# A change to a kernel

A Trainium2 kernel in raw Bass. Each change is traced through the code before it is run; then its result is given, and at the end why.

## The inputs

The reference program's inputs, by name, type and shape:

~~~text
x: float32 [1, 256, 1024]
ctx_4096: float32 [1, 4096, 1024]
L0_xattn_Wq: float32 [1024, 1024]
L0_xattn_bq: float32 [1024]
L0_xattn_Wk: float32 [1024, 1024]
L0_xattn_bk: float32 [1024]
L0_attn_Wq_down: float32 [1024, 128]
L0_attn_Wq_up: float32 [128, 1024]
L0_attn_Wq_rope: float32 [1024, 8192]
L0_attn_Wkv_down: float32 [1024, 128]
L0_attn_Wk_up: float32 [128, 1024]
L0_attn_Wv_up: float32 [128, 1024]
L0_attn_Wk_rope: float32 [1024, 64]
L0_attn_Wo: float32 [1024, 1024]
L0_ffn_W1: float32 [4096, 1024]
L0_ffn_b1: float32 [4096]
L0_ffn_W2: float32 [1024, 4096]
L0_ffn_b2: float32 [1024]
~~~

## The kernel

This version passes the check below. Parts that the changes do not touch are left out, as marked.

~~~python
import math
from contextlib import ExitStack
import concourse.bass as bass
from concourse import mybir
ALU = mybir.AluOpType
ACT = mybir.ActivationFunctionType
AX = mybir.AxisListType
F32 = mybir.dt.float32
F32R = mybir.dt.float32r
BF16 = mybir.dt.bfloat16
F16 = mybir.dt.float16
RMAX = bass.bass_isa.ReduceOp.max
# ... lines 13 to 21 left out
ROPE, HEAD, NHEADS, LATENT = 64, 8, 128, 128
GROUP = 4
SLOTS = 3
class Chain:
    def __init__(self, eng, sem, base=0):
        self.eng, self.sem, self.base, self.n = eng, sem, base, 0
    def __call__(self, ins):
        self.n += 1
        ins.then_inc(self.sem, 1)
        self.eng.wait_ge(self.sem, self.base + self.n)
# ... lines 32 to 38 left out
def build(nc, x, ctx_in, Wq, bq, Wk, bk, Wqd, Wqu, Wqr, Wkvd, Wku, Wvu, Wkr, Wo, W1, b1, W2, b2, out):
    _, T, D = x.shape
    _, S, _ = ctx_in.shape
    F = W1.shape[0]
    QT, KT = T // P, D // P
    NCTX = S // HALF
    NF = F // P
    NG = NHEADS // GROUP
    GC = GROUP * ROPE
    assert T == 256 and D == 1024 and QT == 2 and KT == 8 and NCTX == 8 and NF == 32 and NG == 32
# ... lines 49 to 54 left out
    rope_t = Wqr.rearrange("(k p) n -> p k n", p=P)
    wo_t = Wo.rearrange("(k p) n -> p k n", p=P)
    w1_n = W1.rearrange("(n p) d -> n p d", p=P)
# ... lines 58 to 61 left out
    with top:
        def sb(scope, name, shape, dt=F32):
            return scope.enter_context(nc.sbuf_tensor(name, shape, dt))
        def sem(name):
            return top.enter_context(nc.semaphore(name))
        bank = [top.enter_context(nc.psum_tensor(f"bank{i}", [P, HALF], F32)) for i in range(8)]
        ring = [sb(top, f"ring{i}", [P, CH * D]) for i in range(2)]
        xr = sb(top, "xr", [P, QT, D])
        ident = sb(top, "ident", [P, P])
        zero = sb(top, "zero", [P, HALF], F32R)
        bqc, bkc, b2c = (sb(top, n, [P, KT]) for n in ("bqc", "bkc", "b2c"))
        b1rows = sb(top, "b1rows", [NF, P])
        b1c = sb(top, "b1c", [P, NF])
        stats = sb(top, "stats", [P, QT, 2, 6])
        mv = sb(top, "mv", [P, QT, 2])
        exp_table = sb(top, "exp_table", [P, 1])
        lnv = sb(top, "lnv", [P, 8, QT])
        act_all = sb(top, "act_all", [P, 4, KT, T], F32R)
        act_h = [act_all[:, i, :, :] for i in range(2)]
        act_l = [act_all[:, 2 + i, :, :] for i in range(2)]
        am1 = sb(top, "am1", [P, NF])
        am2 = sb(top, "am2", [P, KT * CH])
        ring_ready = [sem(f"ring_ready{i}") for i in range(2)]
        in_x = [sem(f"in_x{t}") for t in range(QT)]
        in_bias, in_down, in_up = sem("in_bias"), sem("in_down"), sem("in_up")
        consts = sem("consts")
        ln_chain, ln_var, ln_sqrt, ln_y = sem("ln_chain"), sem("ln_var"), sem("ln_sqrt"), sem("ln_y")
        out_done = sem("out_done")
        def raw(i, t=CH):
# ... lines 91 to 102 stand in the diff
            act.activation(exp_table[:, :], value, ACT.Exp)
        LN_LINKS = 8
        def layernorm_stats(dve, n, t):
            link = Chain(dve, ln_chain, (n * QT + t) * LN_LINKS)
            for j in range(2):
                link(dve.bn_stats(stats[:, t, j, :], xr[:, t, j * HALF:(j + 1) * HALF]))
            link(dve.bn_aggr(mv[:, t, :], stats[:, t, :, :]))
            dve.tensor_scalar_add(lnv[:, 0, t:t + 1], mv[:, t, 1:2], EPS).then_inc(ln_var, 1)
        def layernorm_root(act, n, t):
            act.wait_ge(ln_var, n * QT + t + 1)
            act.activation(lnv[:, 1, t:t + 1], lnv[:, 0, t:t + 1], ACT.Sqrt).then_inc(ln_sqrt, 1)
        def layernorm_factor(dve, n, t):
            link = Chain(dve, ln_chain, (n * QT + t) * LN_LINKS + 3)
            var, root, r, rr, w, v, rstd = (lnv[:, i, t:t + 1] for i in range(7))
            dve.wait_ge(ln_sqrt, n * QT + t + 1)
            link(dve.reciprocal(r, root))
            link(dve.tensor_tensor(rr, r, r, ALU.mult))
            dve.wait_ge(ln_var, n * QT + t + 1)
            link(dve.tensor_tensor(w, rr, var, ALU.mult))
            link(dve.tensor_scalar(v, w, -0.5, 1.5, ALU.mult, ALU.add))
# ... lines 123 to 137 left out
        with xs:
# ... lines 139 to 158 left out
            IN_Q, IN_SCORES, IN_ATTEND = 8, 3, 2
# ... lines 160 to 166 left out
            def w1_rows(n):
                return w1_n[ds(n, 1)].rearrange("a p d -> p (a d)")
# ... lines 169 to 174 left out
            with nc.Block() as block:
                @block.sync
                def _(sp):
                    for t in range(QT):
                        sp.dma_start(xr[:, t, :], x_t[:, t, :]).then_inc(in_x[t], 16)
                    for c in range(2):
                        load(sp, c, raw(c), wq_t[:, CH * c:CH * c + CH, :])
                    for c in range(2):
                        sp.wait_ge(tb_ready, YT + KT * (c + 1))
                        load(sp, c, raw(c), wk_t[:, CH * c:CH * c + CH, :])
                        load_panel(sp, c, c, w1_n[c])
                    for c in range(2):
                        if c:
                            for q in range(4, IN_Q):
                                load_panel(sp, q, q % 2, w1_n[q])
                        sp.wait_ge(wk_dve, 2 * (c + 1))
                        sp.wait_ge(wk_pool, 2 * (c + 1))
                        load(sp, c, raw(c), ctx_t[c])
                        if not c:
                            for q in (2, 3):
                                load_panel(sp, q, q % 2, w1_n[q])
# ... lines 196 to 218 left out
                def _(pe):
# ... lines 220 to 228 left out
                    landed(pe, 0, USE_WQ)
# ... lines 230 to 233 left out
                    landed(pe, 1, USE_WQ)
# ... lines 235 to 271 left out
                def _(act):
# ... lines 273 to 278 left out
                    def high(u, dst):
                        act.wait_ge(tb_ready, u + 1)
                        act.activation(dst, bank[u % 4][:, :], ACT.Copy).then_inc(tb_hi, 1)
                    def high_q(r):
                        act.wait_ge(ob_ready, r + 1)
                        act.activation(act_h[1][:, r, :], bank[4 + r % 4][:, 0:T], ACT.Identity,
                                       bias=bqc[:, r:r + 1]).then_inc(ob_hi, 1)
                    def high_wk(c):
                        landed(act, c, USE_WK)
                        act.wait_ge(ob_ready, CH * (c + 1))
                        for j in range(CH):
                            act.activation(nat_h(c)[:, j, :], raw(c)[:, j, :], ACT.Copy).then_inc(wk_hi, 1)
# ... lines 291 to 295 left out
                    act.activation(bk_h[:, :], bkc[:, :], ACT.Copy).then_inc(bk_split, 1)
                    for k in range(KT):
                        high(YT + KT + k, WT_h[1][:, k, :])
                        if k % 2:
                            high_q(k // 2)
                    high_wk(0)
                    for r in range(CH, KT):
                        high_q(r)
                    high_wk(1)
                    for i in range(KT):
                        v = KT + i
                        act.wait_ge(ob_ready, v + 1)
                        act.activation(act_h[0][:, i, :], bank[4 + v % 4][:, 0:T], ACT.Copy).then_inc(ob_hi, 1)
                @block.vector
                def _(dve):
# ... lines 311 to 322 left out
                    def low_q(r):
                        dve.wait_ge(ob_hi, r + 1)
                        dve.scalar_tensor_tensor(out=act_l[1][:, r, :], in0=bank[4 + r % 4][:, 0:T],
                                                 scalar=bqc[:, r:r + 1], in1=f32(act_h[1][:, r, :]),
                                                 op0=ALU.add, op1=ALU.subtract).then_inc(ob_lo, 1)
# ... lines 328 to 341 left out
                    for k in range(KT):
                        low(YT + KT + k, WT_l[1][:, k, :], WT_h[1][:, k, :])
                        if k % 2:
                            low_q(k // 2)
                    low_wk(0)
                    for r in range(CH, KT):
                        low_q(r)
# ... lines 349 to 364 left out
            def high_rows(act, b, n):
                landed(act, b, n)
                for j in range(CH):
                    act.activation(nat_h(b)[:, j, :], raw(b)[:, j, :], ACT.Copy).then_inc(n_hi, 1)
            def low_rows(eng, c1, b, js, done):
                for j in js:
                    eng.wait_ge(n_hi, c1 * CH + (j + 1))
                    eng.tensor_tensor(nat_l(b)[:, j, :], raw(b)[:, j, :], f32(nat_h(b)[:, j, :]), ALU.subtract).then_inc(done, 1)
# ... lines 373 to 375 left out
            with nc.Block() as block:
                @block.sync
                def _(sp):
# ... lines 379 to 384 left out
                    with sp.Fori(0, NCTX // 2 - 1) as i:
                        for b in range(2):
                            load_panels(i, b, (0, 1))
                            sp.wait_ge(sb_ready, i * (2 * KT) + KT * (b + 1))
                            load(sp, b, raw(b), ctx_t[ds(i * 2 + (b + 2), 1)].rearrange("a p t d -> p (a t) d"))
                            load_panels(i, b, (2,))
                    for b in range(2):
                        load_panels(NCTX // 2 - 1, b, (0, 1))
                        sp.wait_ge(sb_ready, KT * (NCTX - 1 + b))
                        load(sp, b, raw(b), ctx_t[b])
                        load_panels(NCTX // 2 - 1, b, (2,))
                @block.tensor
                def _(pe):
# ... lines 398 to 403 left out
                    def step(c, b, n_next, ahead):
                        if ahead:
                            landed(pe, 1 - b, n_next)
# ... lines 407 to 421 left out
                    landed(pe, 0, USE_SCORES)
# ... lines 423 to 432 left out
                def _(act):
                    act.sem_inc(s_out, SBANKS)
                    def high(b, k, count):
                        act.wait_ge(sb_ready, count)
                        act.activation(WT_h[b][:, k, :], bank[k % 4][:, :], ACT.Copy).then_inc(sb_hi, 1)
# ... lines 438 to 494 left out
            down_kr = ring[1][:, KT * GC:KT * GC + KT * P].rearrange("p (k n) -> p k n", k=KT)
            down_q = ring[0][:, KT * GC:2 * KT * GC].rearrange("p (k n) -> p k n", k=KT)
            at = ExitStack()
            with at:
# ... lines 499 to 507 left out
                with nc.Block() as block:
                    @block.sync
                    def _(sp):
# ... lines 511 to 516 left out
                        with sp.Fori(0, NCTX // 2 - 1) as i:
                            for b in range(2):
# ... lines 519 to 521 left out
                                load(sp, b, raw(b), ctx_t[ds(i * 2 + (b + 2), 1)].rearrange("a p t d -> p (a t) d"))
                        for b in range(2):
# ... lines 524 to 526 left out
                            load(sp, b, rope_raw(b), rope_t[:, :, b * GC:(b + 1) * GC])
# ... lines 528 to 531 left out
                    def _(pe):
# ... lines 533 to 545 left out
                        def step(c, b, ahead, end=False):
# ... lines 547 to 553 left out
                            for t, q in order:
                                if q == 0 and t < 2:
                                    pe.wait_ge(n_dve, c * 2 + (t + 1))
                                elif q == 0:
# ... lines 558 to 574 left out
                    def _(act):
# ... lines 576 to 580 left out
                        def turned(c1, b):
                            for h in range(2):
                                act.wait_ge(pt_ready, c1 * 2 + (2 + h + 1))
                                act.activation(pt_h[b][:, 2 * h:2 * h + 2, :].rearrange("p t q -> p (t q)"),
                                               bank[2 * b + h][:, :], ACT.Copy).then_inc(pt_hi, 1)
# ... lines 586 to 599 left out
                    def _(dve):
                        dve.sem_inc(pt_lo, 2)
                        def low_p(c1, b):
                            for h in range(2):
                                dve.wait_ge(pt_hi, c1 * 2 + (h + 1))
                                dve.tensor_tensor(pt_l[b][:, 2 * h:2 * h + 2, :].rearrange("p t q -> p (t q)"),
                                                  bank[2 * b + h][:, :],
                                                  f32(pt_h[b][:, 2 * h:2 * h + 2, :].rearrange("p t q -> p (t q)")),
                                                  ALU.subtract).then_inc(pt_lo, 1)
# ... lines 609 to 613 left out
                        def chunk(i, b):
                            c = i * 2 + b
                            low_rows(dve, c, b, (0, 1), n_dve)
                            low_p(c, b)
                            maxima(i, b)
                        low_p(0, 0)
# ... lines 620 to 656 left out
        with ml:
# ... lines 658 to 668 left out
            def by_head(ap):
                return ap.rearrange("p (n d) -> p n d", d=HEAD)
            con_h = [act_h[1], ring[0][:, KT * GC:2 * KT * GC].bitcast(F32R).rearrange("p (k q) -> p k q", k=KT)]
            con_l = [act_l[1], ring[1][:, KT * GC:2 * KT * GC].bitcast(F32R).rearrange("p (k q) -> p k q", k=KT)]
            HT = P // HEAD
            opv_dram = nc.dram_tensor("opv", [NG, P, T], F32, kind="Internal").ap()
            content_dram = [nc.dram_tensor(f"content_{n}", [KT, SLOTS * P, T], F32, kind="Internal").ap() for n in "qk"]
            yt_ready, yt_hi, yt_lo = sem("yt_ready"), sem("yt_hi"), sem("yt_lo")
            d_hi, d_lo = sem("d_hi"), sem("d_lo")
            e_ready, e_out, kr_hi, kr_lo, k_spread = sem("e_ready"), sem("e_out"), sem("kr_hi"), sem("kr_lo"), sem("k_spread")
            v_ready, v_hi, v_lo = sem("v_ready"), sem("v_hi"), sem("v_lo")
            con_ready, con_hi, con_lo = sem("con_ready"), sem("con_hi"), sem("con_lo")
            stored = [sem(f"stored{u}") for u in range(KT // 2)]
            def store_content(sp, u, i):
                tiles = slice(2 * u, 2 * u + 2)
                for s in range(SLOTS):
                    part = con_l if s == 2 - i else con_h
                    sp.dma_start(content_dram[i][tiles, s * P:(s + 1) * P, :].rearrange("t p q -> p t q"),
                                 f32(part[i][:, tiles, :])).then_inc(stored[u], 16)
            w_hi, w_hi2, w_lo = sem("w_hi"), sem("w_hi2"), sem("w_lo")
# ... lines 689 to 700 stand in the diff
                pool.wait_ge(w_hi2, g + 1)
                pool.tensor_tensor(half_of(l, 1), half_of(r, 1), f32(half_of(h, 1)), ALU.subtract).then_inc(w_lo, 1)
            SHIFT = 10.0 * math.log(2.0)
            filled, cleared, perm = sem("filled"), sem("cleared"), sem("perm")
            with ExitStack() as pr, nc.Block() as block:
                downs = (down_kr, down_q[:, :, 0:P], down_q[:, :, P:2 * P])
                down_h = sb(pr, "down_h", [P, KT, 3 * P], F32R)
                down_l = sb(pr, "down_l", [P, KT, 3 * P], F32R)
                up_q, up_k, up_v = (sb(pr, n, [P, D]) for n in ("up_q", "up_k", "up_v"))
                by_dim = [sb(pr, f"by_dim_{n}", [P, KT, HEAD, HT]) for n in "qk"]
                cq, ckv = sb(pr, "cq", [P, T]), sb(pr, "ckv", [P, T])
                @block.sync
                def _(sp):
                    for dst, w in ((up_q, Wqu), (up_k, Wku), (up_v, Wvu)):
                        sp.dma_start(dst[:, :], w).then_inc(in_up, 16)
                    sp.wait_ge(kr_hi, 2)
                    for b in range(QBUF):
                        sp.dma_start(f32(kmix[0:ROPE, b * GROUP:(b + 1) * GROUP, :]),
                                     f32(krope[0:ROPE, 1, :]).unsqueeze(1).to_broadcast([ROPE, GROUP, T])).then_inc(k_spread, 16)
                    for i in range(2):
                        sp.wait_ge(con_lo, i + 1)
                        store_content(sp, 0, i)
# ... lines 723 to 737 left out
                def _(pe):
# ... lines 739 to 749 left out
                    for u in range(KT // 2):
                        for i, c in enumerate((cq, ckv)):
# ... lines 752 to 755 left out
                            elif n == 2:
# ... lines 757 to 766 left out
                def _(act):
                    layernorm_root(act, 1, 1)
                    act.wait_ge(in_down, 64)
                    for i in range(3):
                        act.activation(down_h[:, :, i * P:(i + 1) * P], downs[i], ACT.Copy).then_inc(d_hi, 1)
                    for kk in range(KT // 2):
                        act.wait_ge(yt_ready, kk + 1)
                        act.activation(act_h[0][:, 2 * kk:2 * kk + 2, :].rearrange("p k q -> p (k q)"),
                                       bank[kk][:, :], ACT.Copy).then_inc(yt_hi, 1)
                    act.wait_ge(in_up, 48)
                    for dst, w in zip(by_dim, (up_q, up_k)):
                        act.activation(dst[:, :, :, :], w[:, :].rearrange("p (t h d) -> p t d h", h=HT, d=HEAD), ACT.Copy).then_inc(perm, 1)
                    load_exp(act, ident[:, 0:1])
                    act.wait_ge(e_ready, 1)
                    for s, rows in enumerate((slice(ROPE, P), slice(0, ROPE))):
                        act.activation(krope[rows, s, :], bank[6][rows, 0:T], ACT.Copy).then_inc(kr_hi, 1)
                    for i, dst in enumerate((cq, ckv)):
                        act.wait_ge(e_ready, i + 2)
                        act.activation(dst[:, :], bank[4 + i][:, 0:T], ACT.Copy).then_inc(e_out, 1)
                    high_w(act, 0)
                    for n in range(KT):
                        u, i = n // 2, n % 2
                        act.wait_ge(con_ready, n + 1)
                        act.activation(con_h[i][:, 2 * u:2 * u + 2, :].rearrange("p k q -> p (k q)"),
                                       bank[4 + n % 4][:, :], ACT.Copy).then_inc(con_hi, 1)
                    for kt in range(QT):
                        for h in range(2):
                            act.wait_ge(v_ready, 2 * kt + h + 1)
                            act.activation(value_part(kt, h, 0), by_head(bank[2 * kt + h][:, :]), ACT.Copy).then_inc(v_hi, 1)
# ... lines 796 to 839 left out
            w1_ready, w1_max = sem("w1_ready"), sem("w1_max")
# ... lines 841 to 860 left out
            def combine(dve, tile, op):
# ... lines 862 to 865 left out
                elif op == 1:
                    dve.wait_ge(o_sum, tile * 3 + 1)
                    dve.tensor_tensor(o, o, part(tile, 2), ALU.add).then_inc(o_sum, 1)
                elif op == 2:
# ... lines 870 to 873 left out
            def ot_high(act, kk):
                act.activation(act_h[1][:, 2 * kk:2 * kk + 2, :], oT[:, 2 * kk:2 * kk + 2, :], ACT.Copy).then_inc(ot_hi, 1)
            def ot_low(dve, kk):
                dve.wait_ge(ot_hi, kk + 1)
                pair = slice(2 * kk, 2 * kk + 2)
                dve.tensor_tensor(act_l[1][:, pair, :], oT[:, pair, :], f32(act_h[1][:, pair, :]), ALU.subtract).then_inc(ot_lo, 1)
            FIRST = -2
            def valid(g):
                return 0 <= g < NG
            with ExitStack() as hd, nc.Block() as block:
                for buffers, p in ((wh, "h"), (wl, "l")):
                    buffers.append(sb(hd, f"w{p}1", [P, KT, GC], F32R))
                qrope = [sb(hd, f"qrope{i}", [P, GROUP, T], F32R) for i in range(QBUF)]
                w1p = sb(hd, "w1p", [P, D])
                LATE = IN_Q + NCTX
                ph, pl = ([sb(hd, f"p{n}{i}", [P, GROUP, QT, T], F16) for i in range(2)] for n in "hl")
                pv_parts = [sb(hd, "pv_parts", [P, 4, T]), rows_q]
                @block.sync
                def _(sp):
                    def content(g):
                        b = g % QBUF
                        if g % 8 == 0:
                            sp.wait_ge(stored[g // 8], 2 * SLOTS * 16)
                        if g >= QBUF:
                            sp.wait_ge(st_ready, (g - QBUF + 1) * GROUP)
                        own = slice(b * GROUP, (b + 1) * GROUP)
                        columns = slice((g % 4) * GROUP * T, (g % 4 + 1) * GROUP * T)
                        for dst, i in ((qmix[b], 0), (kmix[:, own, :], 1)):
                            src = content_dram[i][g // 4].rearrange("(r h) q -> r (h q)", h=HT)
                            sp.dma_start(f32(dst[ROPE:ROPE + SLOTS * HEAD, :, :]).rearrange("p h q -> p (h q)"),
                                         src[:, columns]).then_inc(mix_ready[b], 16)
                    def duplicate(g, pair):
                        b = g % QBUF
                        sp.wait_ge(q_hi, g * GROUP + 2 * pair + 2)
                        for s in range(2):
# ... lines 909 to 918 stand in the diff
                        if valid(g + 2):
                            content(g + 2)
                        if valid(g - 4):
# ... lines 922 to 933 stand in the diff
                    def rope_q(g, pair, k0):
                        if not valid(g):
                            return
                        b = g % 2
                        if k0 % 4 == 0:
                            pe.wait_ge(w_lo, g * 2 + k0 // 4 + 1)
                        if k0 == 0 and g:
                            pe.wait_ge(q_lo, (g - 1) * GROUP + 2 * (pair + 1))
                        for k in (k0, k0 + 1):
                            last = product(pe, bank[pair][:, 0:T],
                                           (wh[b][:, k, pair * P:(pair + 1) * P], wl[b][:, k, pair * P:(pair + 1) * P]),
                                           (act_h[0][:, k, :], act_l[0][:, k, :]), k == 0, k == KT - 1)
                        if k == KT - 1:
                            last.then_inc(q_ready, 1)
                    def scores_q(g, h):
                        if not valid(g):
                            return
                        b, n = g % QBUF, g * GROUP + h
                        if h == 0:
                            pe.wait_ge(mix_ready[b], (g // QBUF + 1) * 2 * 16)
                        if h % 2 == 0:
                            pe.wait_ge(dup_ready[b][h // 2], (g // QBUF + 1) * 2 * 16)
                        if n >= 2:
                            pe.wait_ge(nm_ready, n - 1)
                        for t in range(QT):
                            last = pe.matmul(bank[3 + h % 2][:, t * T:(t + 1) * T], qmix[b][0:96, h, t * P:(t + 1) * P],
                                             kmix[0:96, b * GROUP + h, :], start=True, stop=True)
                        last.then_inc(mx_ready, 1)
                    def turn_max(g):
                        if not valid(g):
# ... lines 964 to 970 left out
                    def scores_k(g, h):
                        if not valid(g):
                            return
                        b, n = g % QBUF, g * GROUP + h
                        if h == 0:
                            pe.wait_ge(m_row, g + 1)
                        if h % 2 == 0:
                            pe.wait_ge(q_lo, n + 2)
                        if n >= 2:
                            pe.wait_ge(p_lo, n - 1)
                        for kt in range(QT):
                            o = bank[5 + h % 2][:, kt * T:(kt + 1) * T]
                            keys = slice(kt * P, (kt + 1) * P)
                            pe.matmul(o, krope[:, h % 2, keys], qrope[b][:, h, :], start=True, stop=False)
                            last = pe.matmul(o, kmix[0:100, b * GROUP + h, keys], qmix[b][0:100, h, :], start=False, stop=True)
                        last.then_inc(st_ready, 1)
                    def attend(g):
                        if not valid(g):
                            return
                        if g == 0:
                            pe.wait_ge(val_ready, 2 * QT)
                        else:
                            pe.wait_ge(o_staged, g)
                        pe.wait_ge(p_lo, (g + 1) * GROUP)
                        steps = [(kt, p) for kt in range(QT) for p in (ph, pl)]
                        for kt, p in steps:
                            for h in range(GROUP):
                                last = pe.matmul(bank[7][h * VW:(h + 1) * VW, 0:T], V16[:, kt, g * GROUP + h, :],
                                                 p[g % 2][:, h, kt, :], start=(kt, p) == steps[0], stop=(kt, p) == steps[-1],
                                                 skip_group_check=True)
                        last.then_inc(pv_ready, 1)
# ... lines 1002 to 1031 stand in the diff
                        if valid(g):
                            if g >= 2:
                                act.wait_ge(q_ready, (g - 1) * 2)
                            high_w(act, g)
                    def high_q(g, pair):
                        if not valid(g):
                            return
                        act.wait_ge(q_ready, g * 2 + pair + 1)
                        for s in range(2):
                            r = slice(s * ROPE, (s + 1) * ROPE)
                            act.activation(qrope[g % QBUF][r, 2 * pair + s, :], bank[pair][r, 0:T], ACT.Copy).then_inc(q_hi, 1)
                    def max_rows(g):
                        if not valid(g):
                            return
                        act.wait_ge(nt_ready, g + 1)
                        act.activation(qmix[g % QBUF][96:100, :, :],
                                       bank[2][0:GROUP, 0:T].unsqueeze(1).to_broadcast([GROUP, GROUP, T]), ACT.Copy,
                                       bias=SHIFT / RSQRT).then_inc(m_row, 1)
                    def exps(g, h):
                        if not valid(g):
                            return
                        n = g * GROUP + h
                        act.wait_ge(st_ready, n + 1)
                        act.activation(bank[5 + h % 2][:, :], bank[5 + h % 2][:, :], ACT.Exp, scale=RSQRT).then_inc(ex_ready, 1)
                    def high_p(g, h):
                        if not valid(g):
                            return
                        n = g * GROUP + h
                        act.wait_ge(ex_ready, n + 1)
                        if g >= 2:
# ... lines 1062 to 1080 stand in the diff
                                ot_high(act, kk)
                    act.wait_ge(o_norm, NG // 4 - 2)
                    ot_high(act, KT // 2 - 2)
                @block.vector
                def _(dve):
                    def maxima(g, h):
                        if valid(g):
                            dve.wait_ge(mx_ready, g * GROUP + h + 1)
                            dve.tensor_reduce(nmax[g % 2][:, :, h:h + 1], bank[3 + h % 2][:, :].rearrange("p (t k) -> p t k", t=QT),
                                              axis=AX.X, op=ALU.max, negate=True).then_inc(nm_ready, 1)
                    def low_q(g, pair):
                        if not valid(g):
                            return
                        dve.wait_ge(q_hi, g * GROUP + 2 * (pair + 1))
                        for s in range(2):
                            h = 2 * pair + s
                            own, other = slice(s * ROPE, (s + 1) * ROPE), slice((1 - s) * ROPE, (2 - s) * ROPE)
                            dve.tensor_tensor(qrope[g % QBUF][other, h, :], bank[pair][own, 0:T], f32(qrope[g % QBUF][own, h, :]),
                                              ALU.subtract).then_inc(q_lo, 1)
                    def low_p(g, h):
                        if valid(g):
                            dve.wait_ge(p_hi, g * GROUP + h + 1)
                            dve.tensor_tensor(pl[g % 2][:, h, :, :].rearrange("p k q -> p (k q)"), bank[5 + h % 2][:, :],
                                              ph[g % 2][:, h, :, :].rearrange("p k q -> p (k q)"), ALU.subtract).then_inc(p_lo, 1)
                    def maximum_w1(n):
                        dve.wait_ge(w1_ready, (n - LATE) * 16 + 16)
                        dve.tensor_reduce(am1[:, n:n + 1], w1p[:, :], axis=AX.X, op=ALU.max,
                                          apply_absolute_value=True).then_inc(w1_max, 1)
                    def combine_next(g):
                        if g >= 8:
# ... lines 1111 to 1127 stand in the diff
                        if g == NG - 2:
                            for kk in range(KT // 2 - 2):
                                ot_low(dve, kk)
                    stage_outputs(dve, NG - 1)
                    for op in range(4):
                        combine(dve, NG // 4 - 2, op)
                    ot_low(dve, KT // 2 - 2)
                @block.gpsimd
                def _(pool):
                    def values():
                        for kt in range(QT):
                            for h in range(2):
                                r = by_head(vrest[:, kt, h * HALF:(h + 1) * HALF])
                                pool.tensor_copy(value_part(kt, h, 1), r).then_inc(val_mid, 1)
                                pool.wait_ge(val_mid, 2 * kt + h + 1)
                                pool.tensor_tensor(value_part(kt, h, 2), r, value_part(kt, h, 1), ALU.subtract).then_inc(val_ready, 1)
                    for g in range(FIRST, NG):
                        if valid(g + 3):
                            if g + 3 >= 2:
                                pool.wait_ge(q_ready, (g + 2) * 2)
                            split_w(pool, g + 3)
                        if g == FIRST + 1:
                            values()
        ff = ExitStack()
        with ff:
# ... lines 1153 to 1176 left out
            with nc.Block() as block:
                @block.sync
                def _(sp):
                    for g in range(NG - 3, NG):
                        load_outputs(sp, g)
                    for c in range(2):
                        sp.wait_ge(wo_dve, DVE_ROWS * (c + 1))
                        sp.wait_ge(wo_pool, (CH - DVE_ROWS) * (c + 1))
                        load(sp, c, raw(c), w1_t[c])
                    with sp.Fori(0, NW1 // 2 - 1) as i:
                        for b in range(2):
                            sp.wait_ge(hb_ready, i * (2 * KT) + KT * (b + 1))
                            load(sp, b, raw(b), w1_t[ds(i * 2 + (b + 2), 1)].rearrange("a p j n -> p (a j) n"))
                    for b in range(2):
                        sp.wait_ge(hb_ready, KT * (NW1 - 1 + b))
                        load(sp, b, raw(b), w2_t[:, CH * b:CH * b + CH, 0:D])
                @block.tensor
                def _(pe):
                    pe.sem_inc(hp_ready, CH)
                    pe.wait_ge(o_staged, NG)
# ... lines 1197 to 1213 left out
                    def first_step():
                        for k in range(KT):
# ... lines 1216 to 1225 left out
                            elif k >= 2:
# ... lines 1227 to 1269 left out
                def _(act):
                    def scale_rows(b, n, j, inverse):
                        if j == 0:
                            landed(act, b, n)
                        act.activation(raw(b)[:, j, :], raw(b)[:, j, :], ACT.Copy, scale=inverse).then_inc(t_ready, 1)
                    def high(c1, b, k):
                        act.wait_ge(b_ready, c1 * KT + (4 + k + 1))
                        act.activation(W_h[b][:, k, :], rnd[k % 4][:, :], ACT.Copy).then_inc(b_hi, 1)
# ... lines 1278 to 1283 left out
                    def step(c, b, n2, inverse, first=False, tiles=TILES_AT):
                        act.wait_ge(hp_ready, c * CH + CH)
                        for k in range(KT):
                            high(c + 1, 1 - b, k)
                            for j in (SCALE_AT_FIRST if first else SCALE_AT)[k]:
                                scale_rows(b, n2, j, inverse(j))
                            for j in tiles[k]:
                                if j == 0 and not first:
                                    act.wait_ge(r_max, c * CH - (CH - 1))
                                biased(c, b, j)
                    for c in range(2):
                        for j in range(CH):
                            if j == 0:
                                landed(act, c, USE_WO)
                            act.activation(WO_h[c][:, j, :], raw(c)[:, j, :], ACT.Copy).then_inc(wo_hi, 1)
                    act.wait_ge(o_norm, NG // 4)
# ... lines 1300 to 1307 left out
                    for kk in range(KT // 2):
                        act.wait_ge(y3_ready, kk + 1)
                        pair = slice(2 * kk, 2 * kk + 2)
                        act.activation(absy[:, pair, :].rearrange("p k q -> p (k q)"), bank[4 + kk][:, :], ACT.Abs).then_inc(ab1, 1)
                        act.activation(yT[:, pair, :].rearrange("p k q -> p (k q)"), bank[4 + kk][:, :], ACT.Copy).then_inc(y3_out, 1)
# ... lines 1313 to 1317 left out
                    def high_y(p):
                        for k in (2 * p, 2 * p + 1):
                            act.wait_ge(q1_b, k + 1)
                            act.activation(act_h[0][:, k, :], yT[:, k, :], ACT.Copy).then_inc(q1_hi, 1)
# ... lines 1322 to 1329 left out
                    step(0, 0, USE_W1 + 1, w1_rows(2), first=True, tiles=TILES_AT_FIRST)
# ... lines 1331 to 1360 left out
                def _(dve):
# ... lines 1362 to 1399 left out
                    for c in range(2):
                        for j in range(CH):
                            if c == 1 and j == 2:
                                for op in range(4):
                                    combine(dve, NG // 4 - 1, op)
# ... lines 1405 to 1433 left out
                    def columns_y(kk):
                        dve.wait_ge(ab1, kk + 1)
                        pair = slice(2 * kk, 2 * kk + 2)
                        link(dve.tensor_reduce(colmax1[:, pair], absy[:, pair, :], axis=AX.X, op=ALU.max))
                        dve.tensor_scalar(inl1[:, pair], colmax1[:, pair], THRESHOLD, None, ALU.is_le).then_inc(y_inl, 1)
# ... lines 1439 to 1459 left out
                    def scaled_y(p):
                        pair = slice(2 * p, 2 * p + 2)
                        dve.tensor_tensor(yT[:, pair, :], yT[:, pair, :], rsx[:, :].unsqueeze(1).to_broadcast([P, 2, T]),
# ... lines 1463 to 1496 left out
            with nc.Block() as block:
# ... lines 1498 to 1503 left out
                def _(sp):
                    with sp.Fori(0, NQ - 1) as i:
                        for b in range(2):
                            sp.wait_ge(j_ready, i * (2 * KT) + KT * (b + 1))
                            load(sp, b, raw(b), w2_t[:, CH * b:CH * b + CH, ds(i * D + D, D)])
# ... lines 1509 to 1513 left out
                def _(pe):
# ... lines 1515 to 1523 left out
                    def step(c, b, nq, ahead, first=False):
                        for k in range(KT):
                            if k < KT - LAG:
                                if not first:
                                    turn(c, b, k + LAG)
                            elif ahead:
# ... lines 1530 to 1551 left out
                    step(0, 0, 0, True, first=True)
# ... lines 1553 to 1560 left out
                def _(act):
                    def scale_rows(c1, b, n, j):
                        if j == 0:
                            landed(act, b, n)
                        act.activation(raw(b)[:, j, :], raw(b)[:, j, :], ACT.Copy,
                                       scale=rw2[:, CH * b + j:CH * b + j + 1]).then_inc(t2_ready, 1)
                    def high(c1, k):
                        act.wait_ge(j_rnd, c1 * KT + (4 + k + 1))
                        act.wait_ge(j_done, c1 * KT + (k + 1))
                        act.activation(V_h[:, k, :], rnd[k % 4][:, :], ACT.Copy).then_inc(j_hi, 1)
                    def high_h(nq, k):
                        n = nq * KT + k
                        act.wait_ge(q2_b, n + 1)
                        act.activation(hq_h[:, ds(n, 1), :].rearrange("p a q -> p (a q)"),
                                       hT[:, ds(n, 1), :].rearrange("p a q -> p (a q)"), ACT.Copy).then_inc(q2_hi, 1)
# ... lines 1576 to 1579 left out
                    def step(c, b, n1, nq, more, first=False):
                        for k in range(KT):
                            for j in SCALE2_AT[k] if n1 is not None and not first else ():
                                scale_rows(c + 1, 1 - b, n1, j)
                            if k < KT - LAG:
                                if not first:
                                    high(c, k + LAG)
                            elif n1 is not None:
# ... lines 1588 to 1590 left out
                    step(0, 0, USE_W2, 0, True, first=True)
# ... lines 1592 to 1610 left out
                def _(dve):
# ... lines 1612 to 1639 left out
                    def step(c, b, nq, ahead, more, first=False):
                        for k in range(KT):
                            if k < KT - LAG:
                                if not first:
                                    rounded(c, k + LAG, nq)
                            elif ahead:
# ... lines 1646 to 1649 left out
                            elif more:
                                low_h(nq * KT + (KT + k))
                    step(0, 0, 0, True, True, first=True)
# ... lines 1653 to 1690 left out
~~~

## The check

Each version is built for the chip and then run in the instruction-level simulator with its race detector on. The run must end, and the outputs must be finite and agree with the reference within bounds. A version can fail by a data race, a semaphore race, a deadlock, NaN or inf, wrong values, a read of memory that it has not written, or a refusal by the build. The simulator fills memory that was never written with NaN and refuses most reads of bytes that still belong to an earlier tile.

## Change 1, to the kernel above

~~~diff
--- before.py
+++ after.py
@@ -91,12 +91,15 @@
             return ring[i][:, :].rearrange("p (t d) -> p t d", t=t)
         def rope_raw(i):
             return ring[i][:, 0:KT * GC].rearrange("p (k n) -> p k n", k=KT)
+        def rope_raw_pair(i):
+            return ring[i][:, :].rearrange("p (k n) -> p k n", k=KT)
         def load(sp, i, view, src):
             sp.dma_start(view, src).then_inc(ring_ready[i], 16)
         def landed(eng, i, n):
             eng.wait_ge(ring_ready[i], n * 16 + 16)
         USE_WQ, USE_WK, USE_SCORES, USE_ATTEND, USE_ROPE = 0, 1, 2, 6, 10
-        USE_WO = USE_ROPE + NG // 2
+        SINGLE = 8
+        USE_WO = USE_ROPE + SINGLE // 2 + (NG - SINGLE) // 4
         USE_W1 = USE_WO + 1
         USE_W2 = USE_W1 + 4
         def load_exp(act, value):
@@ -689,12 +692,19 @@
             wh, wl = ([sb(ml, f"w{p}0", [P, KT, GC], F32R)] for p in "hl")
             def half_of(tile, half):
                 return tile[:, 4 * half:4 * half + 4, :]
+            def raw_w(eng, g):
+                if g < SINGLE:
+                    landed(eng, g % 2, USE_ROPE + g // 2)
+                    return rope_raw(g % 2)
+                pair = g // 2
+                landed(eng, pair % 2, USE_ROPE + SINGLE // 2 + (pair - SINGLE // 2) // 2)
+                return rope_raw_pair(pair % 2)[:, :, (g % 2) * GC:(g % 2 + 1) * GC]
             def high_w(act, g):
-                landed(act, g % 2, USE_ROPE + g // 2)
-                act.activation(half_of(wh[g % 2], 0), half_of(rope_raw(g % 2), 0), ACT.Copy).then_inc(w_hi, 1)
+                r = raw_w(act, g)
+                act.activation(half_of(wh[g % 2], 0), half_of(r, 0), ACT.Copy).then_inc(w_hi, 1)
             def split_w(pool, g):
-                landed(pool, g % 2, USE_ROPE + g // 2)
-                h, l, r = wh[g % 2], wl[g % 2], rope_raw(g % 2)
+                r = raw_w(pool, g)
+                h, l = wh[g % 2], wl[g % 2]
                 pool.tensor_copy(half_of(h, 1), half_of(r, 1)).then_inc(w_hi2, 1)
                 pool.wait_ge(w_hi, g + 1)
                 pool.tensor_tensor(half_of(l, 0), half_of(r, 0), f32(half_of(h, 0)), ALU.subtract).then_inc(w_lo, 1)
@@ -909,10 +919,6 @@
                             h = 2 * pair + s
                             sp.dma_start(f32(qmix[b][0:ROPE, h, :]),
                                          f32(qrope[b][s * ROPE:(s + 1) * ROPE, h, :])).then_inc(dup_ready[b][pair], 16)
-                    def next_w1(n):
-                        if n > LATE:
-                            sp.wait_ge(w1_max, n - LATE)
-                        sp.dma_start(w1p[:, :], w1_n[n]).then_inc(w1_ready, 16)
                     for g in range(FIRST, NG + 1):
                         if valid(g - 2):
                             store_outputs(sp, g - 2)
@@ -922,12 +928,12 @@
                             load_outputs(sp, g - 4)
                         if valid(g + 2):
                             duplicate(g + 2, 0)
-                        if 0 <= g + 2 < 6:
-                            store_content(sp, 1 + (g + 2) // 2, (g + 2) % 2)
+                        if g == FIRST:
+                            store_content(sp, 1, 0)
+                        if 0 <= g + 2 < 5:
+                            store_content(sp, 1 + (g + 3) // 2, (g + 3) % 2)
                         if valid(g + 2):
                             duplicate(g + 2, 1)
-                        if valid(g) and g % 2 == 0:
-                            next_w1(LATE + g // 2)
                     store_outputs(sp, NG - 1)
                 @block.tensor
                 def _(pe):
@@ -1002,30 +1008,44 @@
                     for g in range(FIRST, NG + 1):
                         rope_q(g + 2, 0, 0)
                         rope_q(g + 2, 0, 2)
+                        scores_k(g, 0)
+                        rope_q(g + 2, 0, 4)
                         scores_q(g + 1, 0)
+                        rope_q(g + 2, 1, 0)
                         scores_q(g + 1, 1)
-                        rope_q(g + 2, 0, 4)
-                        rope_q(g + 2, 1, 0)
-                        scores_k(g, 0)
+                        rope_q(g + 2, 0, 6)
+                        rope_q(g + 2, 1, 2)
                         scores_k(g, 1)
-                        rope_q(g + 2, 0, 6)
                         scores_q(g + 1, 2)
-                        rope_q(g + 2, 1, 2)
-                        scores_q(g + 1, 3)
                         rope_q(g + 2, 1, 4)
                         rope_q(g + 2, 1, 6)
+                        scores_q(g + 1, 3)
                         scores_k(g, 2)
+                        attend(g - 1)
                         turn_max(g + 1)
-                        attend(g - 1)
                         scores_k(g, 3)
                 @block.scalar
                 def _(act):
-                    def load_w(g):
-                        if 2 <= g < NG + 2:
-                            b = g % 2
+                    def next_w1(n):
+                        if n > LATE:
+                            act.wait_ge(w1_max, n - LATE)
+                        act.dma_start(w1p[:, :], w1_n[n]).then_inc(w1_ready, 16)
+                    def load_w(step):
+                        g = step + 4
+                        if 2 <= g < SINGLE:
                             act.wait_ge(w_lo, (g - 1) * 2)
-                            if valid(g):
-                                load(act, b, rope_raw(b), rope_t[:, :, g * GC:(g + 1) * GC])
+                            load(act, g % 2, rope_raw(g % 2), rope_t[:, :, g * GC:(g + 1) * GC])
+                        first = SINGLE // 2
+                        pair = first if step == 4 else (step + 5) // 2
+                        if step == 4 or (step > 4 and step % 2 == 1 and pair < NG // 2 + 2):
+                            b = pair % 2
+                            if pair < first + 2:
+                                act.wait_ge(w_lo, (SINGLE - 2 + b + 1) * 2)
+                                act.wait_ge(stored[first - 1], 2 * SLOTS * 16)
+                            else:
+                                act.wait_ge(w_lo, (2 * pair - 2) * 2)
+                            if pair < NG // 2:
+                                load(act, b, rope_raw_pair(b), rope_t[:, :, pair * 2 * GC:(pair + 1) * 2 * GC])
                             else:
                                 load(act, b, raw(b), wo_t[:, CH * b:CH * b + CH, :])
                     def next_w(g):
@@ -1062,19 +1082,21 @@
                             act.wait_ge(pv_ready, g - 1)
                         act.activation(ph[g % 2][:, h, :, :].rearrange("p k q -> p (k q)"), bank[5 + h % 2][:, :], ACT.Copy).then_inc(p_hi, 1)
                     for g in range(FIRST, NG):
-                        load_w(g + 4)
+                        load_w(g)
                         next_w(g + 3)
                         exps(g, 0)
                         high_p(g, 0)
+                        high_q(g + 2, 0)
+                        if valid(g) and g % 2 == 0:
+                            next_w1(LATE + g // 2)
                         exps(g, 1)
-                        high_q(g + 2, 0)
                         high_p(g, 1)
                         high_q(g + 2, 1)
                         exps(g, 2)
                         high_p(g, 2)
+                        max_rows(g + 1)
                         exps(g, 3)
                         high_p(g, 3)
-                        max_rows(g + 1)
                         if g == NG - 2:
                             for kk in range(KT // 2 - 2):
                                 act.wait_ge(o_norm, 2 * kk + 2)
@@ -1111,17 +1133,17 @@
                             combine(dve, (g - 8) // 4, (g - 8) % 4)
                     for g in range(FIRST, NG):
                         maxima(g + 1, 0)
-                        combine_next(g)
                         maxima(g + 1, 1)
                         low_p(g, 0)
+                        low_q(g + 2, 0)
                         maxima(g + 1, 2)
+                        low_p(g, 1)
                         maxima(g + 1, 3)
-                        low_p(g, 1)
-                        low_q(g + 2, 0)
                         low_q(g + 2, 1)
-                        low_p(g, 2)
                         if valid(g - 1):
                             stage_outputs(dve, g - 1)
+                        low_p(g, 2)
+                        combine_next(g)
                         low_p(g, 3)
                         if valid(g) and g % 2 == 1:
                             maximum_w1(LATE + g // 2)
~~~

### Trace

1. The hunks in diff order.
- Helpers: `rope_raw_pair` views all of `ring[i]`. `SINGLE = 8` is new and `USE_WO` is recounted on `ring_ready`.
- `raw_w`: `high_w` and `split_w` take their source from a single or a pair view, touching `wh`, `wl`, `w_hi`, `w_lo`.
- SP: `next_w1` is removed, and `store_content` runs on a new schedule (`stored[u]`).
- PE: reorder of `rope_q` (banks 0, 1), `scores_q` (3, 4), `scores_k` (5, 6), `attend` (7), `turn_max` (2).
- ACT: `next_w1` arrives (`w1p`, `w1_ready`, `w1_max`), and `load_w(step)` loads pairs.
- ACT loop: `high_q` and `max_rows` move earlier.
- DVE: `low_q`, `low_p`, `stage_outputs` and `combine_next` are reordered.

2. Shapes. `down_q` reaches `2 * KT * GC` = 4096 floats in `ring[0]`, and `raw(i)` covers the same tile as `CH * D`. With CH 4 this is 4096, so `rope_raw_pair` is [P, 8, 512]. The source `pair * 2 * GC:(pair + 1) * 2 * GC` is 512 columns. The slice for odd g is columns 256 to 511. No memory is added, and every operand stays in SBUF for ACT and Pool.

3. Do the `ring_ready` counts hold? g 0 to 7 use n = 10 to 13 on each ring. Pair 4 gives 10 + 4 + 0 = 14 and pair 15 gives 14 + 11 // 2 = 19. `USE_WO` = 10 + 4 + 24 // 4 = 20. Contiguous; closed.

4. `load_w` trips. Steps -2 to 3 load g 2 to 7, waiting for `w_lo` at `(g - 1) * 2`, which is the split of g-2. Step 4 loads pair 4 to ring 0 with `w_lo` ≥ 14, so g 6 is split. Step 5 loads pair 5 to ring 1 with 16, so g 7. Step 7 loads pair 6 with 20, so g 9, the last reader of pair 4. Step 27 loads Wo part 0 with 60 (g 29), and step 29 loads part 1 with 64 (g 31). Every split waited for belongs to an earlier ACT step: `split_w(9)` needs `high_w(9)` of step 6. No cycle, and each pair is loaded before `next_w` asks for it (pair 4 at step 4, `high_w(8)` at step 5).

5. What else lives in the upper half of a ring? `con_h[1]` is `ring[0][:, KT * GC:2 * KT * GC]` and `con_l[1]` is the same half of `ring[1]`. Single loads wrote `[:, 0:KT * GC]` only. A pair load writes all 4096 columns, so it overwrites the bytes that `store_content(sp, u, 1)` reads for u = 0 to 3.

6. The stores now run at SP step -2: (1,0), (1,1); step -1: (2,0); step 0: (2,1); step 1: (3,0); step 2: (3,1). All six are present, once each, and `stored[u]` totals 96. Before its pair 4 load ACT waits `stored[first - 1]`, which is `stored[3]` ≥ 96. That covers only the DMAs of u = 3.

7. Is u = 0 ordered otherwise? `content(0)` waits `stored[0]`, its loads raise `mix_ready`, `scores_q` waits on that, and ACT waits on PE results. Yes.
Is u = 1? The only printed wait is in `content(8)`, which SP reaches at step 6. `stored[2]` is waited by `content(16)` at step 14. ACT at step 4 has neither behind it. The `w_lo` ≥ 14 chain goes through `q_ready` and `rope_q(4)`, which leads to content of g ≤ 4 only, hence `stored[0]`.

8. Does the later DMA on the same queue imply the earlier ones? The Trainium skill on DMA says completion is not FIFO per issuing engine and that placing two DMAs on one queue is no substitute for the completion semaphore. It adds that an increment lands after earlier writes of the same SDMA engine. With the 128-partition source and a matching spray this could cover the silicon case, but it is no issue-order guarantee between whole DMAs. The code itself keeps `in_x[t]`, `ring_ready[i]`, `dup_ready[b][pair]` and `stored[u]` apart, which fits a detector that gives no order between DMAs of one queue. The reads `content_dram[1][...] <- part[1][:, 2:4 or 4:6, :]` and the ACT-queue write of `ring[0]` then have no ordering edge. The same holds for `ring[1]` at step 5, read by the `con_l[1]` store. Whether the detector chains the SP queue is not printed.

9. Previously the full-ring write was Wo at step 28 and later, after `content(24)` had waited `stored[3]` and earlier calls the others. That protection came from distance and is gone for u = 1, 2.

10. `next_w1` on ACT: step g even waits `w1_max` ≥ g / 2, given by DVE at the end of step g-1. DVE needs only ACT work of step g-1 for that. The sixteen loads and sixteen maxima match, and `w1p` is not overwritten before its reduction. Closed.

11. PE at step g: `scores_k(g, 0)` needs `m_row` g+1 (ACT step g-1) and `p_lo` ≥ 4g - 1 (DVE step g-1). `rope_q(g + 2, 1, 0)` needs `q_lo` ≥ 4(g+2), from `low_q(g + 1, 1)` in DVE step g-1. `scores_q(g + 1, 2)` needs `maxima(g + 1, 0)`, first in DVE step g. `scores_k(g, 2)` needs `low_p(g, 0)`, and `scores_k(g, 3)` needs `low_p(g, 1)`. `attend(g - 1)` needs `o_staged` g-1, from DVE step g-1. `max_rows(g + 1)` needs `turn_max(g + 1)`, which precedes `scores_k(g, 3)`; ACT takes it before `exps(g, 3)`. No cycle. The interleaved rope groups sit in banks 0 and 1 separately.

12. Does the early `high_q(g + 2, 0)` overwrite a live `qrope`? The old order already ran `high_q(g + 2, 1)` without `scores_k(g, 2)` done, so two buffers would have raced and `QBUF` is at least 3. The previous user is then g-1 or older, finished because `exps(g, 0)` waited `st_ready` 4g + 1. `max_rows(g + 1)` writes rows 96 to 99 of another buffer than group g's. Closed.

13. DVE: `combine_next` runs after `stage_outputs`. If `load_outputs` at SP step 4t + 4 waits for tile t-2, that finishes in DVE step 4t + 3, before anything it depends on from SP step 4t + 4. The helper bodies are left out, so nothing more is claimed.

14. Weighing: counts, schedules and reorders close. The exposed access is the first pair load into `ring[0]` at ACT step 4 (then `ring[1]`), over content still being read by stores of u = 1 and 2, guarded only by `stored[3]`. The forecast is a data race, uncertain only in how the detector treats DMAs that share a queue.

Verdict before the run: it fails with a data race (chance of passing: 40 in 100).

### Result

The version passed the check. It also gave the right result on a Trainium2 chip.

## Why change 1 passed

A near version deadlocked:

~~~text
DeadlockException: Deadlock detected!
simulate(): machine quiescent with 15 timeline(s) still parked — deadlock:
  The program has branches, so an instruction said to be still to come may never run.
  Core 0: ACT is stuck at I-8389 (EventSemaphore, just before kernel.py:1075): w_lo (Sem166) is 64 and must be >= 68. Everything found on this core that adds to it has run; PL I-9527 (TensorTensor, kernel.py:712) is the last in program order.
  Core 0: PE is stuck at I-7304 (Matmult, kernel.py:990): p_lo (Sem191) is 124 and must be >= 125. DVE I-9272 (TensorTensor, kernel.py:1125) would add 1, but DVE is stuck at it; 3 more instructions would add to it.
[cut]
~~~

From that version to this one:

~~~diff
--- before.py
+++ after.py
@@ -1038,5 +1038,5 @@
                         first = SINGLE // 2
                         pair = first if step == 4 else (step + 5) // 2
-                        if step == 4 or (step > 4 and step % 2 == 1):
+                        if step == 4 or (step > 4 and step % 2 == 1 and pair < NG // 2 + 2):
                             b = pair % 2
                             if pair < first + 2:
@@ -1047,5 +1047,5 @@
                             if pair < NG // 2:
                                 load(act, b, rope_raw_pair(b), rope_t[:, :, pair * 2 * GC:(pair + 1) * 2 * GC])
-                            elif pair < NG // 2 + 2:
+                            else:
                                 load(act, b, raw(b), wo_t[:, CH * b:CH * b + CH, :])
                     def next_w(g):
~~~

The easiest place to break is the tail of `load_w(step)`. The loop runs `for g in range(FIRST, NG)`, so its last step is 31. There `pair = (31 + 5) // 2 = 18`. The wait would be `act.wait_ge(w_lo, (2 * pair - 2) * 2)`, which is 68. `split_w` adds two per group over 32 groups, so `w_lo` ends at 64.

The near version allowed every odd step above 4. Its `elif pair < NG // 2 + 2:` skipped only the load, after the wait. The message shows this: ACT is stuck with `w_lo` 64 against 68, and every increment found has run. The PE wait on `p_lo` 125 fits step 31, where `scores_k(31, 2)` has n = 126. DVE is likely held by the missing `p_hi` from ACT.

Here `pair < NG // 2 + 2` is in the outer test. 18 < 18 is false, so no wait is issued. Pairs 16 and 17, at steps 27 and 29, wait for 60 and 64 and load Wo. The rule, from the code and the message, is that a wait may not exceed the total increments.

The pair loads over `con_h[1]` and `con_l[1]` are held by `act.wait_ge(stored[first - 1], 2 * SLOTS * 16)`. Its 96 counts the six content stores of u = 3, the last content stores that SP issues.

The trace in hindsight. Step 8 went wrong. It cited the lack of FIFO completion between DMAs, but the access is a load overwriting what earlier stores read. The Trainium skill on DMA says that within one queue of one engine, when a later descriptor completes, an earlier one has finished reading. The printed stores for u = 1, 2 and 3 all go through `store_content` on SP with equal shapes. Their 128-partition outer dimension gives 16 engines each, so full completion of u = 3 covers the earlier reads. The skill illustrates its FIFO warning with DMAs that use different numbers of engines, and its statement that a shared queue is no substitute for the semaphore concerns a DMA that reads what an earlier one writes. Step 8 also inferred the detector's rule from separate semaphores; the pass shows only that no race was reported, not which edge it used.

Step 4 stopped at step 29 and never ran step 31, the loop's last odd step. Putting 31 into `(step + 5) // 2` gives 18, and shows that the new `pair < NG // 2 + 2` is what avoids a wait for 68. Steps 5 to 7 found the right overlap, and step 9 rightly said distance no longer protects it.

To carry over. When a prefetch schedule is regrouped, run its condition on the loop's last iterations and compare each wait with the semaphore's final total, even where no load follows. For a buffer overwritten after stores from it, ask whether the stores' reads are done: same queue and same engines with the last one complete suffices for reads, by the Trainium skill on DMA.
